# A change to a kernel

A Trainium2 kernel in raw Bass. Each change is traced through the code before it is run; then its result is given, and at the end why.

## The inputs

From the reference program:

~~~python
kernel_name = 'mk_vit_tower_d1_tok_img1024_r4_1e1252'
~~~

The reference program's inputs, by name, type and shape:

~~~text
x: float32 [8, 3, 256, 256]
L0_tok_scharr: float32 [2, 1, 3, 3]
L0_attn_norm1_w: float32 [256]
L0_attn_norm1_b: float32 [256]
L0_attn_norm2_w: float32 [256]
L0_attn_norm2_b: float32 [256]
L0_attn_wq: float32 [256, 256]
L0_attn_wk: float32 [256, 256]
L0_attn_wv: float32 [256, 256]
L0_attn_wo: float32 [256, 256]
L0_attn_w1: float32 [1024, 256]
L0_attn_b1: float32 [1024]
L0_attn_w2: float32 [256, 1024]
L0_attn_b2: float32 [256]
L0_attn_ls1: float32 [256]
L0_attn_ls2: float32 [256]
L0_ffn_gate_w: float32 [16, 256]
L0_ffn_w1: float32 [16, 128, 256]
L0_ffn_w3: float32 [16, 128, 256]
L0_ffn_w2: float32 [16, 256, 128]
L0_ffn_sw1: float32 [128, 256]
L0_ffn_sw3: float32 [128, 256]
L0_ffn_sw2: float32 [256, 128]
~~~

## The kernel

This version passes the check below. Parts that the changes do not touch are left out, as marked.

~~~python
from contextlib import ExitStack
import numpy as np
import concourse.bass as bass
from concourse import mybir
F32 = mybir.dt.float32
F32R = mybir.dt.float32r
I32 = mybir.dt.int32
BF16 = mybir.dt.bfloat16
ALU = mybir.AluOpType
ACT = mybir.ActivationFunctionType
AX = mybir.AxisListType
P = 128
NIMG, NCH, D = 8, 3, 256
T = 256
NT = T // P
KC = D // P
TILES = NIMG * NT
HEADS, HD = 16, 16
# ... lines 19 to 26 left out
NBLK = NIMG * T // BLK
BT = BLK // P
GRAY = (0.2989, 0.587, 0.114)
EPS = 1e-5
ROOT_BITS = float(0x5F3759DF)
MASKED = -1e30
NG = 4
# ... lines 34 to 46 stand in the diff
def build(nc, x, shift, scharr_rows, scharr, ident, ident16, mask0, mask1, rope_cos_t, rope_sin_t,
          wqkT, wvT, woT, ls1_rows, n1w, n1b, n2w, n2b, w1T, b1, w2T, b2_rows, ls2_rows,
          gateT, e13T, e2T, out):
    with ExitStack() as ctx:
        def sb(name, shape, dt=F32, until=ctx):
            return until.enter_context(nc.sbuf_tensor(name, shape, dt))
        def ps(name, shape):
            return ctx.enter_context(nc.psum_tensor(name, shape, F32))
        sem = {n: ctx.enter_context(nc.semaphore(n)) for n in STAGES}
# ... lines 56 to 59 left out
        wo = sb("wo", [P, KC, D])
        ls1 = sb("ls1", [P, D])
        ls2 = sb("ls2", [P, D])
        b2 = sb("b2", [P, D])
        norm_wb = sb("norm_wb", [P, 4, KC])
        w1 = sb("w1", [P, KC, FFN])
        b1c = sb("b1c", [P, FC])
        w2 = sb("w2", [P, FC, D])
        gate = sb("gate", [P, KC, EXPERTS])
        Hb = sb("Hb", [P, TILES, D])
        XT = sb("XT", [P, KC, NIMG * T], F32R)
        XTlow = sb("XTlow", [P, KC, NIMG * T], F32R)
        stats3 = sb("stats3", [P, 2, NT, 6])
        mv3 = sb("mv3", [P, 2, NT, 2])
        vars3 = sb("vars3", [P, 1, NT])
        root3 = sb("root3", [P, 3, 1, NT])
        with ExitStack() as phase:
            xin = sb("xin", [P, 2, NCH, NT, D], until=phase)
            gray = sb("gray", [P, 2, NT, D + 2], until=phase)
            halo = sb("halo", [3, 2, NT, D], until=phase)
            edge = sb("edge", [P, 2, NT, D], until=phase)
            xhat = sb("xhat", [P, NT, D], until=phase)
            hT = sb("hT", [P, KC, T], until=phase)
# ... lines 83 to 90 left out
            wqk = sb("wqk", [P, KC, 2 * D], until=phase)
            wv = sb("wv", [P, KC, D], until=phase)
# ... lines 93 to 95 left out
            QKT = sb("QKT", [P, 2, 2, PAIRS, T], F32R, phase)
# ... lines 97 to 100 left out
            AO = sb("AO", [P, 2, NT, D], until=phase)
            x1 = sb("x1", [P, 2, NT, D], until=phase)
            x2 = sb("x2", [P, NT, D], until=phase)
            aoT = sb("aoT", [P, KC, T], until=phase)
            wos = sb("wos", [P, NT, D], until=phase)
            xhat2 = sb("xhat2", [P, NT, D], until=phase)
            h2 = sb("h2", [P, KC, T], until=phase)
# ... lines 108 to 112 left out
            root2 = sb("root2", [P, 3, 1, NT], until=phase)
        w13 = sb("w13", [P, 2, KC, 2 * HID])
        we2 = sb("we2", [P, 2, D])
        w1high = sb("w1high", [P, KC, FFN], F32R)
        w1low = sb("w1low", [P, KC, FFN], F32R)
        w2high = sb("w2high", [P, FC, D], F32R)
        w2low = sb("w2low", [P, FC, D], F32R)
# ... lines 120 to 126 stand in the diff
        gatelow = sb("gatelow", [P, KC, EXPERTS], F32R)
        logitsT = sb("logitsT", [EXPERTS, BLK])
        gmax = sb("gmax", [P, BT])
        gsh = sb("gsh", [P, BT, EXPERTS])
        gexp = sb("gexp", [P, BT, EXPERTS + TOPK])
        top8 = sb("top8", [P, BT, 8])
        keys = sb("keys", [P, BT, 8])
# ... lines 134 to 138 left out
        w13high = sb("w13high", [P, 2, KC, 2 * HID], F32R)
        w13low = sb("w13low", [P, 2, KC, 2 * HID], F32R)
        we2high = sb("we2high", [P, 2, D], F32R)
        we2low = sb("we2low", [P, 2, D], F32R)
# ... lines 143 to 152 left out
        def wait_apart(eng, signal, value, carrier):
            eng.wait_ge(signal, value)
            if not isinstance(value, int):
                eng.sem_inc(carrier, 1)
# ... lines 157 to 161 left out
        later_constants = (
            (wo[:], woT), (ls1[:], ls1_rows), (norm_wb[:, 2], n2w), (norm_wb[:, 3], n2b),
            (w1[:], w1T), (b1c[:], b1), (w2[:], w2T), (b2[:], b2_rows), (ls2[:], ls2_rows), (gate[:], gateT))
        def at(n, count):
            return slice(n, n + count) if isinstance(n, int) else bass.ds(n, count)
        xv = x.rearrange("i c (t p) d -> p i c t d", p=P)
        ov = out.rearrange("i (t p) d -> p (i t) d", p=P)
        x_loaded = (sem["x_loaded0"], sem["x_loaded1"])
        halo_loaded = (sem["halo_loaded0"], sem["halo_loaded1"])
        w_loaded = (sem["w_loaded0"], sem["w_loaded1"])
# ... lines 172 to 178 stand in the diff
        @block.sync
        def _(sp):
            def load_x(i, u):
                w(sp, sem["gray_ready"], i - 1)
                for c in range(NCH):
                    sp.dma_start(xin[:, u, c], xv[:, at(i, 1), c].rearrange("p i t d -> p (i t) d")
                                 ).then_inc(x_loaded[u], 16)
            def load_halo(m, u):
                sp.wait_ge(sem["gray_ready"], m + 1)
                for t in range(NT):
                    row = gray[(0, P - 1)[t]:(1, P)[t], u, 1 - t, :]
                    shifts = bass.AP(tensor=row.tensor, offset=row.offset, ap=[row.ap[0], [1, 3], [1, D]])
# ... lines 191 to 205 left out
            for dst, src in later_constants:
                sp.dma_start(dst, src).then_inc(sem["const_b"], 16)
            def load_expert(e, u):
                w(sp, sem["we_low"], 2 * (e - 1))
                sp.dma_start(w13[:, u], e13T[:, at(e, 1)].rearrange("p e c h -> p (e c) h")).then_inc(w_loaded[u], 16)
                sp.dma_start(we2[:, u], e2T[:, at(e, 1)].rearrange("p e d -> p (e d)")).then_inc(w_loaded[u], 16)
            load_halo(1, 1)
            with sp.Fori(1, NIMG // 2) as j:
# ... lines 214 to 222 left out
            for b in range(NBLK):
                sp.wait_ge(sem["acc_ready"], CREDIT_ACC + BT * (NBLK * EXPERTS + b + 1))
                sp.dma_start(ov[:, BT * b:BT * b + BT], Hb[:, BT * b:BT * b + BT]).then_inc(sem["out_stored"], 16)
            sp.wait_ge(sem["out_stored"], 16 * NBLK)
        @block.gpsimd
        def _(pool):
            pool.sem_inc(sem["h2T_low"], CREDIT_LOW)
            pool.sem_inc(sem["base_ready"], CREDIT_LOW)
            pool.memset(halo_band[:], 0.0).then_inc(sem["memset_done"], 1)
            pool.memset(gray[:], 0.0).then_inc(sem["memset_done"], 1)
            pool.wait_ge(sem["memset_done"], 2)
            def make_gray(i, u):
                w(pool, sem["conv_done"], 2 * (i - 1))
                wait_apart(pool, x_loaded[u], 8 * NCH * (i - u) + 16 * NCH, sem["pool_carrier"])
# ... lines 237 to 245 stand in the diff
                w(pool, sem["rope_low"], 4 * (m - 1) + 2 * t + 2)
                pool.tensor_tensor(qkr[:, t], rcos[:, t], rsin[:, t], ALU.add).then_inc(sem["rope_ready"], 1)
            def rope_low(m, t):
                for qk, (high, low) in enumerate(((slice(0, 4, 2), slice(1, 4, 2)), (slice(0, 2), slice(2, 4)))):
                    pool.wait_ge(sem["rope_high"], 4 * m + 2 * t + qk + 1)
# ... lines 251 to 261 stand in the diff
                at_l = at(l * T, T)
                pool.tensor_tensor(XTlow[:, :, at_l], h2[:], XT[:, :, at_l].bitcast(F32), ALU.subtract
                                   ).then_inc(sem["h2T_low"], 1)
            def step(i, u, front, tail, gray_next):
                if gray_next:
                    make_gray(i + 2, u)
                if tail:
                    residual(i - 1, 1 - u)
                if front:
                    for t in range(NT):
                        rope_add(i + 1, t)
                    for t in range(NT):
# ... lines 274 to 286 stand in the diff
                step(2 * j + 2, 0, True, True, True)
            step(NIMG - 3, 1, True, True, True)
            step(NIMG - 2, 0, True, True, False)
            pool.wait_ge(sem["w1_high"], 1)
            pool.tensor_tensor(w1low[:], w1[:], w1high[:].bitcast(F32), ALU.subtract).then_inc(sem["w1_low"], 1)
            residual(NIMG - 2, 0)
            pool.wait_ge(sem["w2_high"], 1)
            pool.tensor_tensor(w2low[:], w2[:], w2high[:].bitcast(F32), ALU.subtract).then_inc(sem["w2_low"], 1)
            h2_low(NIMG - 2)
            pool.sem_inc(sem["hidden_low"], CREDIT_HIDDEN)
            def block_low(b, columns):
                for f in columns:
                    pool.wait_ge(sem["hidden_high"], FC * b + f + 1)
                    pool.tensor_tensor(Glow[:, f], gelu[:, f % 2], G[:, f].bitcast(F32), ALU.subtract
                                       ).then_inc(sem["hidden_low"], 1)
            block_low(0, range(0, 2))
            residual(NIMG - 1, 1)
            block_low(0, range(2, FC - 1))
            h2_low(NIMG - 1)
# ... lines 306 to 315 left out
            def hidden_low(n, q):
# ... lines 317 to 321 left out
            pool.sem_inc(sem["hid_low"], CREDIT_HID)
            hidden_low(0, 0)
            hidden_low(1, 1)
            with pool.Fori(0, EXPERTS // 2) as j:
                for q in range(2, 2 * NBLK + 2):
                    hidden_low(2 * NBLK * j + q, q)
                    if q % NBLK in (2, 3):
                        weights_low(2 * j + q // NBLK + 1, (q // NBLK + 1) % 2, q % NBLK - 2)
            for q in range(2, NBLK):
                hidden_low(NBLK * EXPERTS + q, q)
        @block.tensor
        def _(pe):
# ... lines 334 to 339 left out
            def conv(m, v):
# ... lines 341 to 343 left out
                for f in range(2):
                    for dx in range(3):
                        pe.matmul(Fb[f][:], band[:, f, dx], gray[:, v, :, dx:dx + D], start=(dx == 0), stop=False)
                    for t in range(NT):
                        mm = pe.matmul(Fb[f][:, t * D:t * D + D], halo_band[:, f, t],
                                       halo[:, v, t],
                                       start=False, stop=(t == NT - 1))
                    mm.then_inc(sem["conv_done"], 1)
            def turn(dst, src):
                for c in range(KC):
                    for t in range(NT):
                        mm = pe.transpose(dst[:, c * T + t * P:c * T + t * P + P], src[:, t, c * P:c * P + P], idf[:])
                return mm
            def project(dst, src, weights):
                for t in range(NT):
                    for c in range(KC):
                        mm = pe.matmul(dst[:, t * D:t * D + D], src[:, c, t * P:t * P + P], weights[:, c],
                                       start=(c == 0), stop=(c == KC - 1))
                return mm
            def norm_turn(m):
                pe.wait_ge(sem["xhat_ready"], NT * (m + 1))
                w(pe, sem["aoT_copied"], m - 1)
                turn(Fb[0], xhat).then_inc(sem["xT_done"], 1)
            def project_qk(m, t):
                if t == 0:
                    pe.wait_ge(sem["hT_ready"], KC * (m + 1))
                    w(pe, sem["wo_scaled"], m - 1)
                for c in range(KC):
                    mm = pe.matmul(Fb[1 - t][:], hT[:, c, t * P:t * P + P], wqk[:, c],
                                   start=(c == 0), stop=(c == KC - 1))
# ... lines 374 to 377 left out
            def turn_qk(m, n):
                t, qk, half = n // 4, n // 2 % 2, n % 2
# ... lines 380 to 382 left out
                if n == 1:
                    pe.wait_ge(sem["rope_terms"], 6 * m + 6)
                    w(pe, sem["h2_ready"], KC * (m - 1))
                if n >= 2:
                    pe.wait_ge(sem["qkT_dve"] if half else sem["qkT_act"], 4 * m + n // 2)
                for j in range(4):
                    heads = slice(8 * half + 2 * j, 8 * half + 2 * j + 2)
                    mm = pe.transpose(Fb[1 - half][:, j * P:j * P + P],
                                      qks[:, t, qk, heads].rearrange("p h a d -> p (h a d)").bitcast(F32), idf[:])
                mm.then_inc(sem["qkT_done"], 1)
            def heads_out(l, v, front):
                pe.wait_ge(sem["ao_ready"], NG * (l + 1))
                if front:
                    pe.wait_ge(sem["abs_ready"], 2 * (l + 3))
                else:
                    pe.wait_ge(sem["h2_ready"], KC * l)
                turn(Fb[0], AO[:, v]).then_inc(sem["aoT_done"], 1)
            def project_out(l):
                pe.wait_ge(sem["aoT_copied"], l + 1)
                project(Fb[1], aoT, wo).then_inc(sem["wo_done"], 1)
            def norm2_turn(l, front):
                pe.wait_ge(sem["xhat2_ready"], NT * (l + 1))
                if front:
                    pe.wait_ge(sem["rope_terms"], 6 * (l + 3))
                turn(Fb[0], xhat2).then_inc(sem["x2T_done"], 1)
            def scores(i, u, n):
# ... lines 409 to 418 left out
                m = (msk0 if k == 0 else msk1)[:].unsqueeze(1).broadcast_to([P, len(heads), keys])
                pe.matmul(S[k][:].rearrange("p (h k) -> p h k", k=keys), idb[:], m, start=True, stop=False)
                r = slice(ROWS * (g % 2), ROWS * (g % 2) + ROWS)
                for slot, j in enumerate(heads):
                    pair = 4 * (g // 2) + j
                    mm = pe.matmul(S[k][:, slot * keys:slot * keys + keys],
                                   QKT[r, u, 0, pair, 0:P] if k == 0 else QKT[r, u, 0, pair, P:T],
# ... lines 426 to 451 left out
            def step(i, u, front, tail):
                for n in range(UNITS):
# ... lines 454 to 456 left out
                    if front and n == 0:
                        conv(i + 1, 1 - u)
                    if tail and n == 1:
                        heads_out(i - 1, 1 - u, front)
                    if tail and n == 2:
                        project_out(i - 1)
                    if front and n == 4:
                        project_qk(i + 1, 0)
                        project_qk(i + 1, 1)
                    if front and n == 5:
                        project_v(i + 1)
                    if tail and n == 7:
                        norm2_turn(i - 1, front)
                    if front and n >= 8:
# ... lines 471 to 474 left out
                    if front and n == 3:
                        norm_turn(i + 1)
                if front:
# ... lines 478 to 480 left out
                if front:
                    scores(i + 1, 1 - u, 1)
            pe.wait_ge(sem["const_a"], 16 * len(first_constants))
            pe.wait_ge(sem["band_ready"], 6)
# ... lines 485 to 494 left out
            pe.wait_ge(sem["const_b"], 16 * len(later_constants))
            step(0, 0, True, False)
            with pe.Fori(0, (NIMG - 2) // 2) as j:
                step(2 * j + 1, 1, True, True)
                step(2 * j + 2, 0, True, True)
            step(NIMG - 1, 1, False, True)
            def hidden_layer(b, columns):
                for f in columns:
                    pe.wait_ge(sem["gelu_done"], CREDIT_GELU + FC * b + f - 3)
                    mm = in_parts(pe, bank[f % 4][:], (
                        ((part[:, c, f * P:f * P + P] for part in (w1high, w1low)),
# ... lines 506 to 512 stand in the diff
                    for t in range(2):
                        k = (2 * half + t) * P
                        mm = in_parts(pe, Y[half][:, t * D:t * D + D], [
                            ((part[:, f, k:k + P] for part in (G, Glow)),
                             (part[:, f] for part in (w2high, w2low)))],
                            f == 0 and t == 0, f == FC - 1 and t == 1)
                mm.then_inc(sem["ffn2_done"], 1)
            def turn_experts_input(b):
                for half in range(2):
                    pe.wait_ge(sem["xf_ready"], NT * (2 * b + half + 1))
                    if half == 0:
# ... lines 524 to 526 left out
                    turn(turn_bank[half], XF[:, half]).then_inc(sem["xfT_done"], 1)
            def gate_product(b):
                pe.wait_ge(sem["xfT_low"], 2 * b + 2)
                in_parts(pe, turn_bank[0][0:EXPERTS, :], (
                    ((part[:, c] for part in (gatehigh, gatelow)),
                     (part[:, c, at(b * BLK, BLK)] for part in (XT, XTlow))) for c in range(KC))
# ... lines 533 to 539 left out
            pe.wait_ge(sem["w1_low"], 1)
            pe.wait_ge(sem["exp_done"], UNITS * NIMG)
            pe.wait_ge(sem["pT_copied"], UNITS * NIMG)
            hidden_layer(0, range(0, 1))
            heads_out(NIMG - 1, 1, False)
            hidden_layer(0, range(1, 2))
            project_out(NIMG - 1)
            hidden_layer(0, range(2, FC - 1))
            norm2_turn(NIMG - 1, False)
            hidden_layer(0, range(FC - 1, FC))
            pe.wait_ge(sem["w2_low"], 1)
            pe.wait_ge(sem["ao_ready"], NG * NIMG)
# ... lines 552 to 554 left out
            pe.wait_ge(sem["h2T_low"], CREDIT_LOW + NIMG)
# ... lines 556 to 563 left out
            def moe_hidden(n, q, e):
# ... lines 565 to 568 left out
                for which in range(2):
                    mm = in_parts(pe, bank[2 * which + q % 2][:], (
                        ((part[:, u, c, which * HID:which * HID + HID] for part in (w13high, w13low)),
                         (part[:, c, b * BLK:b * BLK + BLK] for part in (XT, XTlow))) for c in range(KC)))
                mm.then_inc(sem["moe_h_done"], 1)
            def moe_out(n, q, e):
# ... lines 575 to 577 left out
                for half in range(2):
                    pe.wait_ge(sem["acc_ready"], CREDIT_ACC + BT * (n - 2) + 2 * half + 2)
                    for t in range(2):
                        k = (2 * half + t) * P
                        mm = in_parts(pe, bank[4 + 2 * (q % 2) + half][:, t * D:t * D + D], [
                            ((part[:, q % 2, k:k + P] for part in (hidhigh, hidlow)),
                             (part[:, q // NBLK] for part in (we2high, we2low)))])
                    mm.then_inc(sem["moe_out_done"], 1)
            moe_hidden(0, 0, 0)
            moe_hidden(1, 1, 0)
# ... lines 588 to 594 stand in the diff
                for q in range(2 * NBLK):
                    moe_hidden(2 * NBLK * j + q + 2, (q + 2) % (2 * NBLK), 2 * j + (q + 2) // NBLK)
                    moe_out(2 * NBLK * j + q, q, 2 * j + q // NBLK)
            for q in range(NBLK):
                if q + 2 < NBLK:
                    moe_hidden(NBLK * EXPERTS + q + 2, q + 2, EXPERTS)
                moe_out(NBLK * EXPERTS + q, q, EXPERTS)
        @block.scalar
        def _(act):
            def edges(m):
                w(act, sem["h_ready"], m)
                for f in range(2):
                    act.wait_ge(sem["conv_done"], 2 * m + f + 1)
                    act.activation(edge[:, f], Fb[f][:].rearrange("p (t d) -> p t d", t=NT), ACT.Abs,
                                   scale=0.5).then_inc(sem["abs_ready"], 1)
            def norm_copy(m):
                act.wait_ge(sem["xT_done"], m + 1)
                w(act, sem["v_done"], m)
                for c in range(KC):
                    act.activation(hT[:, c], Fb[0][:, c * T:c * T + T], ACT.Identity,
                                   scale=norm_wb[:, 0, c:c + 1], bias=norm_wb[:, 1, c:c + 1]).then_inc(sem["hT_ready"], 1)
            def v_copy(m, v):
                act.wait_ge(sem["v_done"], m + 1)
                w(act, sem["pv_done"], UNITS * (m - 1))
                act.activation(V[:, v, :, :, 0:HD], Fb[1][:].rearrange("p (t h d) -> p t h d", t=NT, h=HEADS),
                               ACT.Identity).then_inc(sem["v_ready"], 1)
            def rope_high(m, t):
                act.wait_ge(sem["rope_ready"], NT * m + t + 1)
                w(act, sem["qkT_done"], 8 * m)
                for qk, high in enumerate((slice(0, 4, 2), slice(0, 2))):
                    act.activation(qks[:, t, qk, :, high], qkr[:, t, qk].unsqueeze(2).broadcast_to([P, HEADS, 2, HD]),
                                   ACT.Identity).then_inc(sem["rope_high"], 1)
            def qkT_copy(m, v, n):
                t, qk = n // 4, n // 2 % 2
                act.wait_ge(sem["qkT_done"], 8 * m + n + 1)
                act.activation(QKT[:, v, qk, 0:4, t * P:t * P + P], Fb[1][:].rearrange("p (j k) -> p j k", j=4),
                               ACT.Identity).then_inc(sem["qkT_act"], 1)
            def ao_copy(l):
# ... lines 633 to 646 stand in the diff
                act.wait_ge(sem["negmax_ready"], UNITS * i + n + 1)
                w(act, sem["pT_done"], UNITS * i + n - 1)
                for h in range(heads):
                    a = act.activation(prob[:, n % 2, h * keys:h * keys + keys], S[k][:, h * keys:h * keys + keys],
                                       ACT.Exp, bias=negmax[:, u, n, h:h + 1])
                a.then_inc(sem["exp_done"], 1)
            def step(i, u, front, tail):
                exps(i, u, 0)
                for n in range(UNITS):
                    if n + 1 < UNITS:
                        exps(i, u, n + 1)
                    if front and n == 0:
                        edges(i + 1)
                    if tail and n == 1:
                        ao_copy(i - 1)
                    if front and n == 3:
# ... lines 663 to 672 stand in the diff
            edges(0)
            norm_copy(0)
            act.wait_ge(sem["ones_set"], 1)
            v_copy(0, 0)
            for t in range(NT):
                rope_high(0, t)
            for n in range(0, 8, 2):
                qkT_copy(0, 0, n)
            act.wait_ge(sem["const_b"], 16 * len(later_constants))
            step(0, 0, True, False)
            with act.Fori(0, (NIMG - 2) // 2) as j:
                step(2 * j + 1, 1, True, True)
                step(2 * j + 2, 0, True, True)
            act.wait_ge(sem["conv_done"], 2 * NIMG)
            act.wait_ge(sem["h_ready"], NIMG)
            act.wait_ge(sem["v_done"], NIMG)
            act.wait_ge(sem["rope_ready"], NT * NIMG)
            act.activation(w1high[:], w1[:], ACT.Identity).then_inc(sem["w1_high"], 1)
            act.activation(w2high[:], w2[:], ACT.Identity).then_inc(sem["w2_high"], 1)
            step(NIMG - 1, 1, False, True)
            def hidden_layer(b, columns):
                for f in columns:
                    act.wait_ge(sem["ffn1_done"], FC * b + f + 1)
                    act.wait_ge(sem["hidden_low"], CREDIT_HIDDEN + FC * b + f - 1)
                    act.activation(gelu[:, f % 2], bank[f % 4][:], ACT.Gelu, bias=b1c[:, f:f + 1]
                                   ).then_inc(sem["gelu_done"], 1)
                    act.wait_ge(sem["gelu_done"], CREDIT_GELU + FC * b + f + 1)
                    act.activation(G[:, f], gelu[:, f % 2], ACT.Identity).then_inc(sem["hidden_high"], 1)
            def experts_input(b, half):
                r = 2 * b + half
                act.wait_ge(sem["xfT_done"], r + 1)
                act.activation(XT[:, :, at(r * T, T)], turn_bank[half][:].rearrange("p (c k) -> p c k", c=KC),
                               ACT.Identity).then_inc(sem["xfT_copied"], 1)
            def gate_copy(b):
                act.wait_ge(sem["gateT_done"], b + 1)
                w(act, sem["gate_done"], b)
                act.activation(logitsT[:], turn_bank[0][0:EXPERTS, :], ACT.Identity).then_inc(sem["gateT_copied"], 1)
            def gate_exp(b):
                act.wait_ge(sem["gate_shift"], b + 1)
                act.activation(gexp[:, :, 0:EXPERTS], gsh[:], ACT.Exp).then_inc(sem["gate_exp"], 1)
            act.sem_inc(sem["gelu_done"], CREDIT_GELU)
            act.wait_ge(sem["pv_done"], UNITS * NIMG)
            hidden_layer(0, range(0, 1))
# ... lines 716 to 721 stand in the diff
            act.activation(w13high[:, 0], w13[:, 0], ACT.Identity).then_inc(sem["we_high"], 1)
            act.activation(we2high[:, 0], we2[:, 0], ACT.Identity).then_inc(sem["we_high"], 1)
            with act.Fori(1, NBLK) as b:
                hidden_layer(b, range(0, FC - 1))
                experts_input(b - 1, 0)
                experts_input(b - 1, 1)
                hidden_layer(b, range(FC - 1, FC))
# ... lines 729 to 734 left out
            def hidden_high(n, q):
# ... lines 736 to 738 left out
                act.activation(hidhigh[:, q % 2], hid[:, q % 2], ACT.Identity).then_inc(sem["hid_high"], 1)
            def weights_high(e, u):
                act.wait_ge(w_loaded[u], 16 * (e - u) + 32)
                act.wait_ge(sem["moe_out_done"], CREDIT_OUT + 2 * NBLK * (e - 1))
                act.activation(w13high[:, u], w13[:, u], ACT.Identity).then_inc(sem["we_high"], 1)
                act.activation(we2high[:, u], we2[:, u], ACT.Identity).then_inc(sem["we_high"], 1)
# ... lines 745 to 749 left out
            hidden_high(0, 0)
            hidden_high(1, 1)
            gate_exp(NBLK - 1)
            with act.Fori(0, EXPERTS // 2) as j:
                for q in range(2, 2 * NBLK + 2):
                    gated(2 * NBLK * j + q, q)
                    hidden_high(2 * NBLK * j + q, q)
                    if q % NBLK == 2:
                        weights_high(2 * j + q // NBLK + 1, (q // NBLK + 1) % 2)
            for q in range(2, NBLK):
                gated(NBLK * EXPERTS + q, q)
                hidden_high(NBLK * EXPERTS + q, q)
        @block.vector
        def _(dve):
# ... lines 764 to 769 left out
            def inverse_root(v, r, m, done):
                y, a, b = r[:, 0], r[:, 1], r[:, 2]
                dve.tensor_scalar(y.bitcast(I32), v.bitcast(I32), -0.5, ROOT_BITS, ALU.mult, ALU.add
                                  ).then_inc(done, 1)
                for it in range(3):
                    dve.wait_ge(done, 10 * m + 3 * it + 1)
                    dve.scalar_tensor_tensor(out=a, in0=v, scalar=-0.5, in1=y, op0=ALU.mult, op1=ALU.mult
                                             ).then_inc(done, 1)
                    dve.wait_ge(done, 10 * m + 3 * it + 2)
                    dve.tensor_tensor(b, a, y, ALU.mult).then_inc(done, 1)
                    dve.wait_ge(done, 10 * m + 3 * it + 3)
                    dve.scalar_tensor_tensor(out=y, in0=b, scalar=1.5, in1=y, op0=ALU.add, op1=ALU.mult
                                             ).then_inc(done, 1)
                dve.wait_ge(done, 10 * m + 10)
            def tile_of(buf, m):
                return lambda t: buf[:, at(NT * m + t, 1)].rearrange("p a d -> p (a d)")
            def edge_sum(m):
                dve.wait_ge(sem["abs_ready"], 2 * (m + 1))
                dve.tensor_tensor(Hb[:, at(NT * m, NT)], edge[:, 0], edge[:, 1], ALU.add).then_inc(sem["h_ready"], 1)
                wait_apart(dve, sem["h_ready"], m + 1, sem["dve_carrier"])
                norm_stats(0, m, tile_of(Hb, m), sem["stats1"], sem["mv1"])
            def first_norms(m):
                v = mv[:, 0, :, 1]
                dve.wait_ge(sem["mv1"], NT * (m + 1))
                dve.tensor_scalar(vars1[:, 0], v, EPS, None, ALU.add).then_inc(sem["vars1"], 1)
                dve.tensor_scalar(vars1[:, 1], v, 1.0 + EPS, EPS * EPS, ALU.mult, ALU.add
# ... lines 796 to 798 left out
            def normalize_tokens(m, v):
                w(dve, sem["x2_ready"], m - 1)
                for t in range(NT):
                    dve.tensor_scalar(x1[:, v, t], tile_of(Hb, m)(t), mv[:, 0, t, 0:1],
                                      root1[:, 0, 0, t:t + 1], ALU.subtract, ALU.mult).then_inc(sem["x1_ready"], 1)
            def normalize_first(m):
                w(dve, sem["xT_done"], m)
                for t in range(NT):
                    dve.tensor_scalar(xhat[:, t], tile_of(Hb, m)(t), mv[:, 0, t, 0:1],
                                      root1[:, 0, 1, t:t + 1], ALU.subtract, ALU.mult).then_inc(sem["xhat_ready"], 1)
            def rope(m, t):
# ... lines 810 to 812 left out
                half = HD // 2
                cos = cosT[:, t].unsqueeze(2).broadcast_to([P, 2, HEADS, HD])
                sin = sinT[:, t].unsqueeze(2).broadcast_to([P, 2, HEADS, HD])
                dve.tensor_tensor(rcos[:, t], qk, cos, ALU.mult).then_inc(sem["rope_terms"], 1)
                dve.tensor_tensor(rsin[:, t, :, :, 0:half], qk[:, :, :, half:HD], sin[:, :, :, 0:half], ALU.mult
                                  ).then_inc(sem["rope_terms"], 1)
                dve.tensor_tensor(rsin[:, t, :, :, half:HD], qk[:, :, :, 0:half], sin[:, :, :, half:HD], ALU.mult
# ... lines 820 to 825 left out
            def scale_out(l):
                dve.wait_ge(sem["wo_done"], l + 1)
                dve.tensor_tensor(wos[:], Fb[1][:].rearrange("p (t d) -> p t d", t=NT),
                                  ls1[:].unsqueeze(1).broadcast_to([P, NT, D]), ALU.mult).then_inc(sem["wo_scaled"], 1)
            def second_stats(l):
                wait_apart(dve, sem["x2_ready"], l + 1, sem["dve_carrier"])
                norm_stats(1, l, lambda t: x2[:, t], sem["stats2"], sem["mv2"])
            def second_norm(l):
                dve.wait_ge(sem["mv2"], NT * (l + 1))
                dve.tensor_scalar(vars2[:, 0], mv[:, 1, :, 1], EPS, None, ALU.add).then_inc(sem["vars2"], 1)
                dve.wait_ge(sem["vars2"], l + 1)
                inverse_root(vars2[:], root2, l, sem["root2"])
                for t in range(NT):
                    dve.tensor_scalar(xhat2[:, t], x2[:, t], mv[:, 1, t, 0:1], root2[:, 0, 0, t:t + 1],
                                      ALU.subtract, ALU.mult).then_inc(sem["xhat2_ready"], 1)
# ... lines 841 to 850 left out
            def divide(i, u, g):
# ... lines 852 to 855 left out
                dve.tensor_tensor(ao, Ov[:, :, :, 0:HD], rinv[:, g].unsqueeze(3).broadcast_to([P, NT, 4, HD]),
                                  ALU.mult).then_inc(sem["ao_ready"], 1)
            def step(i, u, front, tail):
                for n in range(UNITS):
# ... lines 860 to 864 left out
                    if front and n == 0:
                        edge_sum(i + 1)
                    if front and n == 1:
                        first_norms(i + 1)
                    if front and n == 1:
                        normalize_first(i + 1)
                    if tail and n == 2:
                        scale_out(i - 1)
                    if tail and n == 3:
                        second_stats(i - 1)
                    if front and n in (4, 5):
                        rope(i + 1, n - 4)
                    if tail and n == 5:
                        second_norm(i - 1)
                    if front and n == 9:
                        normalize_tokens(i + 1, 1 - u)
                    if front and n >= 8:
                        qkT_copy(i + 1, 1 - u, 2 * (n - 8) + 1)
                if front:
                    row_max(i + 1, 1 - u, 0)
# ... lines 885 to 890 stand in the diff
                    dve.wait_ge(sem["band_part"], 6 * dy)
                for f in range(2):
                    for dx in range(3):
                        tap = schr[:, 9 * f + 3 * dy + dx:9 * f + 3 * dy + dx + 1]
                        o = band[:, f, dx]
                        done = sem["band_ready"] if dy == 2 else sem["band_part"]
                        if dy == 0:
                            dve.tensor_scalar(o, shf[:, dy], tap, None, ALU.mult).then_inc(done, 1)
                        else:
                            dve.scalar_tensor_tensor(out=o, in0=shf[:, dy], scalar=tap, in1=o,
                                                     op0=ALU.mult, op1=ALU.add).then_inc(done, 1)
# ... lines 902 to 912 left out
            dve.wait_ge(sem["const_b"], 16 * len(later_constants))
            step(0, 0, True, False)
            with dve.Fori(0, (NIMG - 2) // 2) as j:
                step(2 * j + 1, 1, True, True)
                step(2 * j + 2, 0, True, True)
            step(NIMG - 1, 1, False, True)
            scale_out(NIMG - 1)
            second_stats(NIMG - 1)
            second_norm(NIMG - 1)
# ... lines 922 to 934 stand in the diff
                for t in range(NT):
                    dve.bn_stats(stats3[:, half, t], tile_of(Hb, r)(t)).then_inc(sem["stats3"], 1)
                wait_apart(dve, sem["stats3"], NT * (r + 1), sem["dve_carrier"])
                for t in range(NT):
                    dve.bn_aggr(mv3[:, half, t], stats3[:, half, t]).then_inc(sem["mv3"], 1)
                dve.wait_ge(sem["mv3"], NT * (r + 1))
                dve.tensor_scalar(vars3[:, 0], mv3[:, half, :, 1], EPS, None, ALU.add).then_inc(sem["vars3"], 1)
                dve.wait_ge(sem["vars3"], r + 1)
                inverse_root(vars3[:], root3, r, sem["root3"])
                w(dve, sem["xfT_done"], 2 * b + half - 1)
                for t in range(NT):
                    dve.tensor_scalar(XF[:, half, t], tile_of(Hb, r)(t), mv3[:, half, t, 0:1],
                                      root3[:, 0, 0, t:t + 1], ALU.subtract, ALU.mult).then_inc(sem["xf_ready"], 1)
            def low_part(b, half):
                r = 2 * b + half
                dve.wait_ge(sem["xfT_copied"], r + 1)
                tokens = at(r * T, T)
                dve.tensor_tensor(XTlow[:, :, tokens], turn_bank[half][:].rearrange("p (c k) -> p c k", c=KC),
                                  XT[:, :, tokens].bitcast(F32), ALU.subtract).then_inc(sem["xfT_low"], 1)
            logits = gate_bank[:, 0:BT * EXPERTS].rearrange("p (k e) -> p k e", e=EXPERTS)
            def gate_shift(b):
# ... lines 956 to 959 left out
                dve.tensor_tensor(gsh[:], logits, gmax[:].unsqueeze(2).broadcast_to([P, BT, EXPERTS]),
                                  ALU.subtract).then_inc(sem["gate_shift"], 1)
            def combine(b):
# ... lines 963 to 967 left out
                dve.tensor_reduce(tsum[:], top8[:, :, 0:TOPK], AX.X, ALU.add).then_inc(sem["sum_ready"], 1)
# ... lines 969 to 973 left out
                dve.wait_ge(sem["replaced"], BT * (b + 1))
                dve.scalar_tensor_tensor(out=pick[:], in0=repl[:, :, 0:EXPERTS], scalar=-8.0,
                                         in1=gexp[:, :, 0:EXPERTS], op0=ALU.is_lt, op1=ALU.mult
                                         ).then_inc(sem["picked"], 1)
                dve.wait_ge(sem["picked"], b + 1)
                dve.wait_ge(sem["inv_ready"], b + 1)
                dve.tensor_tensor(comb[:, 0:EXPERTS, at(BT * b, BT)].rearrange("p e k -> p k e"), pick[:],
# ... lines 981 to 987 stand in the diff
            for k in range(TOPK):
                dve.memset(gexp[:, :, EXPERTS + k:EXPERTS + k + 1], -1.0 - k).then_inc(sem["keys_set"], 1)
                dve.memset(keys[:, :, TOPK + k:TOPK + k + 1], -1.0 - k).then_inc(sem["keys_set"], 1)
            dve.wait_ge(sem["keys_set"], 9)
            output_rows(0, 0)
            output_rows(0, 1)
            with dve.Fori(1, NBLK) as b:
                low_part(b - 1, 0)
# ... lines 996 to 1003 stand in the diff
                dve.tensor_tensor(hid[:, q % 2], silu[:, q % 2], bank[2 + q % 2][:], ALU.mult
                                  ).then_inc(sem["prod_ready"], 1)
            def accumulate(n, q, e):
                for t in range(BT):
                    if t % 2 == 0:
                        dve.wait_ge(sem["moe_out_done"], CREDIT_OUT + 2 * n + t // 2 + 1)
                    k = BT * (q % NBLK) + t
                    y = bank[4 + 2 * (q % 2) + t // 2][:, (t % 2) * D:(t % 2) * D + D]
                    dve.wait_ge(sem["acc_ready"], CREDIT_ACC + BT * (n - 1) + t)
                    dve.scalar_tensor_tensor(out=Hb[:, k], in0=y,
                                             scalar=comb[:, at(e, 1), k:k + 1].rearrange("p a b -> p (a b)"),
                                             in1=Hb[:, k], op0=ALU.mult, op1=ALU.add).then_inc(sem["acc_ready"], 1)
# ... lines 1016 to 1021 left out
            dve.sem_inc(sem["acc_ready"], CREDIT_ACC)
# ... lines 1023 to 1030 left out
def kernel(**inputs):
# ... lines 1032 to 1037 left out
    def rows(a):
        return np.ascontiguousarray(np.broadcast_to(a, (P, a.size)))
    def columns(a):
        return np.ascontiguousarray(a.reshape(-1, P).T)
# ... lines 1042 to 1049 left out
    angle = np.outer(np.arange(T, dtype=np.float32), inv_freq.astype(np.float32)).astype(np.float32)
# ... lines 1051 to 1061 left out
    arrays = {
# ... lines 1063 to 1065 left out
        "wqkT": chunks(np.concatenate([f[a + "wq"].T, f[a + "wk"].T], 1)), "wvT": chunks(f[a + "wv"].T),
        "woT": chunks(f[a + "wo"].T), "ls1_rows": rows(f[a + "ls1"]),
        "n1w": columns(f[a + "norm1_w"]), "n1b": columns(f[a + "norm1_b"]),
        "n2w": columns(f[a + "norm2_w"]), "n2b": columns(f[a + "norm2_b"]),
        "w1T": chunks(f[a + "w1"].T), "b1": columns(f[a + "b1"]), "w2T": chunks(f[a + "w2"].T),
        "b2_rows": rows(f[a + "b2"]), "ls2_rows": rows(f[a + "ls2"]), "gateT": chunks(f["L0_ffn_gate_w"].T),
        "e13T": np.ascontiguousarray(e13.reshape(EXPERTS + 1, KC, P, 2 * HID).transpose(2, 0, 1, 3)),
# ... lines 1073 to 1077 left out
    result = nc.dram_tensor("result", (NIMG, T, D), F32, kind="ExternalOutput").ap()
# ... lines 1079 to 1081 left out
~~~

## The check

Each version is built for the chip and then run in the instruction-level simulator with its race detector on. The run must end, and the outputs must be finite and agree with the reference within bounds. A version can fail by a data race, a semaphore race, a deadlock, NaN or inf, wrong values, a read of memory that it has not written, or a refusal by the build. The simulator fills memory that was never written with NaN and refuses most reads of bytes that still belong to an earlier tile.

## Change 1, to the kernel above

~~~diff
--- before.py
+++ after.py
@@ -34,13 +34,13 @@
 UNITS = 3 * NG
 STAGES = """
 x_loaded0 x_loaded1 halo_loaded0 halo_loaded1 halo_band_loaded filter_loaded const_a const_b w_loaded0 w_loaded1 memset_done pool_carrier dve_carrier pe_carrier ones_set
-gray_part gray_ready band_part band_ready conv_done abs_ready h_ready
+gray_first gray_part gray_ready band_part band_ready conv_done abs_ready h_ready
 stats1 mv1 vars1 root1 x1_ready xhat_ready
 xT_done hT_ready qk_done v_done rope_terms rope_ready rope_high rope_low v_ready qkT_done qkT_act qkT_dve
 scores_done negmax_ready exp_done pT_done pT_copied pv_done recip_ready ao_ready
-aoT_done aoT_copied wo_done wo_scaled x2_ready base_ready
+aoT_done aoT_copied wo_done wo_scaled x2_ready base_part base_ready bias_scaled
 stats2 mv2 vars2 root2 xhat2_ready x2T_done h2_ready h2T_ready h2T_low
-w1_high w1_low w2_high w2_low ffn1_done gelu_done hidden_high hidden_low ffn2_done ffn_bias ffn_scaled h3_ready stats3 mv3 vars3 root3 xf_ready
+w1_high w1_low w2_high w2_low ffn1_done gelu_done hidden_high hidden_low ffn2_done ffn_scaled h3_ready stats3 mv3 vars3 root3 xf_ready
 xfT_done xfT_copied xfT_low gate_high gate_low gateT_done gateT_copied gate_done gate_max gate_shift gate_exp top_ready keys_set keys_ready replaced picked
 sum_ready inv_ready combine_ready we_high we_low moe_h_done silu_done prod_ready hid_high hid_low moe_out_done acc_ready out_stored
 """.split()
@@ -120,7 +120,6 @@
         G = sb("G", [P, FC, BLK], F32R)
         Glow = sb("Glow", [P, FC, BLK], F32R)
         gelu = sb("gelu", [P, 2, BLK])
-        fb = sb("fb", [P, 2, 2, D])
         fs = sb("fs", [P, 2, 2, D])
         XF = sb("XF", [P, 2, NT, D])
         gatehigh = sb("gatehigh", [P, KC, EXPERTS], F32R)
@@ -172,7 +171,7 @@
         Y = [bank[4], bank[5]]
         turn_bank = [bank[6], bank[7]]
         gate_bank = bank[7]
-        CREDIT_GELU, CREDIT_BIAS = 4, 2
+        CREDIT_GELU, CREDIT_SCALED = 4, 2
         CREDIT_PROD, CREDIT_OUT, CREDIT_ACC = 2, 4, 8
         CREDIT_HIDDEN, CREDIT_HID, CREDIT_LOW = 2, 2, 1
         block = ctx.enter_context(nc.Block())
@@ -237,9 +236,9 @@
                 g = gray[:, u, :, 1:D + 1]
                 for c in range(NCH):
                     pool.tensor_scalar(xin[:, u, c], xin[:, u, c], GRAY[c], None, ALU.mult).then_inc(sem["gray_part"], 1)
-                pool.wait_ge(sem["gray_part"], 4 * i + 3)
+                pool.wait_ge(sem["gray_part"], 4 * i - 1)
                 pool.tensor_tensor(g, xin[:, u, 0], xin[:, u, 1], ALU.add).then_inc(sem["gray_part"], 1)
-                pool.wait_ge(sem["gray_part"], 4 * i + 4)
+                pool.wait_ge(sem["gray_part"], 4 * i)
                 pool.tensor_tensor(g, g, xin[:, u, 2], ALU.add).then_inc(sem["gray_ready"], 1)
             def rope_add(m, t):
                 pool.wait_ge(sem["rope_terms"], 3 * (NT * m + t + 1))
@@ -251,11 +250,14 @@
                     pool.tensor_tensor(qks[:, t, qk, :, low], qkr[:, t, qk].unsqueeze(2).broadcast_to([P, HEADS, 2, HD]),
                                        qks[:, t, qk, :, high].bitcast(F32), ALU.subtract).then_inc(sem["rope_low"], 1)
             def residual(l, u):
+                h = Hb[:, at(NT * l, NT)]
+                pool.tensor_tensor(h, h, b2[:].unsqueeze(1).broadcast_to([P, NT, D]), ALU.add
+                                   ).then_inc(sem["base_part"], 1)
                 pool.wait_ge(sem["wo_scaled"], l + 1)
                 pool.wait_ge(sem["base_ready"], CREDIT_LOW + l)
                 pool.tensor_tensor(x2[:], wos[:], x1[:, u], ALU.add).then_inc(sem["x2_ready"], 1)
                 pool.wait_ge(sem["x2_ready"], l + 1)
-                h = Hb[:, at(NT * l, NT)]
+                wait_apart(pool, sem["base_part"], l + 1, sem["pool_carrier"])
                 pool.tensor_tensor(h, h, x2[:], ALU.add).then_inc(sem["base_ready"], 1)
             def h2_low(l):
                 pool.wait_ge(sem["h2T_ready"], l + 1)
@@ -274,13 +276,17 @@
                         rope_low(i + 1, t)
                 if tail:
                     h2_low(i - 1)
-            make_gray(0, 0)
             pool.memset(V[:], 1.0).then_inc(sem["ones_set"], 1)
+            pool.wait_ge(sem["gray_first"], NCH)
+            pool.sem_inc(sem["gray_ready"], 1)
             make_gray(1, 1)
             for t in range(NT):
                 rope_add(0, t)
             for t in range(NT):
                 rope_low(0, t)
+            pool.wait_ge(sem["const_b"], 16 * len(later_constants))
+            pool.tensor_tensor(b2[:], b2[:], ls2[:], ALU.mult).then_inc(sem["bias_scaled"], 1)
+            pool.wait_ge(sem["bias_scaled"], 1)
             step(0, 0, True, False, True)
             with pool.Fori(0, (NIMG - 4) // 2) as j:
                 step(2 * j + 1, 1, True, True, True)
@@ -506,7 +512,7 @@
                          (part[:, c, at(b * BLK, BLK)] for part in (XT, XTlow))) for c in range(KC)))
                     mm.then_inc(sem["ffn1_done"], 1)
             def output_layer(b, half):
-                pe.wait_ge(sem["ffn_bias"], CREDIT_BIAS + 2 * b + half - 1)
+                pe.wait_ge(sem["ffn_scaled"], CREDIT_SCALED + 2 * b + half - 1)
                 for f in range(FC):
                     if half == 0:
                         pe.wait_ge(sem["hidden_low"], CREDIT_HIDDEN + FC * b + f + 1)
@@ -588,7 +594,7 @@
             turn_experts_input(NBLK - 1)
             gate_product(NBLK - 1)
             turn_gate(NBLK - 1)
-            pe.wait_ge(sem["ffn_bias"], CREDIT_BIAS + 2 * NBLK)
+            pe.wait_ge(sem["ffn_scaled"], CREDIT_SCALED + 2 * NBLK)
             pe.wait_ge(sem["gate_shift"], NBLK)
             pe.sem_inc(sem["moe_out_done"], CREDIT_OUT)
             with pe.Fori(0, EXPERTS // 2) as j:
@@ -633,14 +639,15 @@
                 act.wait_ge(sem["aoT_done"], l + 1)
                 act.activation(aoT[:], Fb[0][:].rearrange("p (c k) -> p c k", c=KC), ACT.Identity
                                ).then_inc(sem["aoT_copied"], 1)
+            def h2_high(l):
+                act.wait_ge(sem["h2_ready"], KC * (l + 1))
+                act.activation(XT[:, :, at(l * T, T)], h2[:], ACT.Identity).then_inc(sem["h2T_ready"], 1)
             def norm2_copy(l):
                 act.wait_ge(sem["x2T_done"], l + 1)
                 act.wait_ge(sem["h2T_low"], CREDIT_LOW + l)
                 for c in range(KC):
                     act.activation(h2[:, c], Fb[0][:, c * T:c * T + T], ACT.Identity,
                                    scale=norm_wb[:, 2, c:c + 1], bias=norm_wb[:, 3, c:c + 1]).then_inc(sem["h2_ready"], 1)
-                act.wait_ge(sem["h2_ready"], KC * (l + 1))
-                act.activation(XT[:, :, at(l * T, T)], h2[:], ACT.Identity).then_inc(sem["h2T_ready"], 1)
             def exps(i, u, n):
                 k = n % 3
                 heads, keys = (4, P) if k == 0 else (2, 2 * P)
@@ -663,10 +670,12 @@
                         norm_copy(i + 1)
                     if front and n == 5:
                         v_copy(i + 1, 1 - u)
+                    if front and n in (6, 7):
+                        rope_high(i + 1, n - 6)
                     if tail and n == 7:
                         norm2_copy(i - 1)
-                    if front and n in (6, 7):
-                        rope_high(i + 1, n - 6)
+                    if tail and n == 10:
+                        h2_high(i - 1)
                     if front and n >= 8:
                         qkT_copy(i + 1, 1 - u, 2 * (n - 8))
             act.wait_ge(sem["const_a"], 16 * len(first_constants))
@@ -716,6 +725,7 @@
             ao_copy(NIMG - 1)
             hidden_layer(0, range(1, FC - 1))
             norm2_copy(NIMG - 1)
+            h2_high(NIMG - 1)
             hidden_layer(0, range(FC - 1, FC))
             act.activation(gatehigh[:], gate[:], ACT.Identity).then_inc(sem["gate_high"], 1)
             act.wait_ge(w_loaded[0], 32)
@@ -885,6 +895,14 @@
                 divide(i, u, NG - 1)
                 if front:
                     row_max(i + 1, 1 - u, 1)
+            dve.wait_ge(sem["memset_done"], 2)
+            dve.wait_ge(x_loaded[0], 16 * NCH)
+            g = gray[:, 0, :, 1:D + 1]
+            dve.tensor_scalar(g, xin[:, 0, 0], GRAY[0], None, ALU.mult).then_inc(sem["gray_first"], 1)
+            for c in (1, 2):
+                dve.wait_ge(sem["gray_first"], c)
+                dve.scalar_tensor_tensor(out=g, in0=xin[:, 0, c], scalar=GRAY[c], in1=g, op0=ALU.mult, op1=ALU.add
+                                         ).then_inc(sem["gray_first"], 1)
             dve.wait_ge(sem["filter_loaded"], 16 * len(filters))
             for dy in range(3):
                 if dy:
@@ -922,13 +940,9 @@
             def output_rows(b, half):
                 r = 2 * b + half
                 dve.wait_ge(sem["ffn2_done"], r + 1)
-                y = fb[:, half]
-                dve.tensor_tensor(y, Y[half][:].rearrange("p (t d) -> p t d", t=2),
-                                  b2[:].unsqueeze(1).broadcast_to([P, 2, D]), ALU.add).then_inc(sem["ffn_bias"], 1)
-                dve.wait_ge(sem["ffn_bias"], CREDIT_BIAS + r + 1)
-                dve.tensor_tensor(fs[:, half], y, ls2[:].unsqueeze(1).broadcast_to([P, 2, D]),
-                                  ALU.mult).then_inc(sem["ffn_scaled"], 1)
-                dve.wait_ge(sem["ffn_scaled"], r + 1)
+                dve.tensor_tensor(fs[:, half], Y[half][:].rearrange("p (t d) -> p t d", t=2),
+                                  ls2[:].unsqueeze(1).broadcast_to([P, 2, D]), ALU.mult).then_inc(sem["ffn_scaled"], 1)
+                dve.wait_ge(sem["ffn_scaled"], CREDIT_SCALED + r + 1)
                 h = Hb[:, at(2 * r, 2)]
                 dve.tensor_tensor(h, h, fs[:, half], ALU.add).then_inc(sem["h3_ready"], 1)
                 wait_apart(dve, sem["h3_ready"], r + 1, sem["dve_carrier"])
@@ -981,7 +995,7 @@
                                   tinv[:].unsqueeze(2).broadcast_to([P, BT, EXPERTS]), ALU.mult
                                   ).then_inc(sem["combine_ready"], 1)
                 dve.wait_ge(sem["combine_ready"], b + 1)
-            dve.sem_inc(sem["ffn_bias"], CREDIT_BIAS)
+            dve.sem_inc(sem["ffn_scaled"], CREDIT_SCALED)
             dve.sem_inc(sem["prod_ready"], CREDIT_PROD)
             dve.wait_ge(sem["base_ready"], CREDIT_LOW + NIMG)
             dve.memset(comb[:, EXPERTS], 1.0).then_inc(sem["keys_set"], 1)
@@ -996,8 +1010,8 @@
                 low_part(b - 1, 1)
                 gate_shift(b - 1)
                 output_rows(b, 0)
+                output_rows(b, 1)
                 combine(b - 1)
-                output_rows(b, 1)
             def product(n, q):
                 dve.wait_ge(sem["silu_done"], n + 1)
                 dve.wait_ge(sem["hid_low"], CREDIT_HID + n - 1)
~~~

### Trace

1. The diff in order.
 - STAGES: adds `gray_first`, `base_part`, `bias_scaled`; drops `ffn_bias`.
 - SBUF: drops `fb` (2*2*256*4 = 4096 bytes per partition).
 - Credits: `CREDIT_BIAS` becomes `CREDIT_SCALED`, 2.
 - Pool `make_gray`: the `gray_part` thresholds drop by 4.
 - Pool `residual`: adds `b2` to `Hb` first, with `base_part`.
 - Pool prologue: image 0 is no longer grayed there; `gray_ready` is raised after `gray_first`; `b2` is multiplied by `ls2` in place.
 - PE: two waits move to `ffn_scaled`.
 - ACT: `h2_high` is split off and run at n == 10; `rope_high` goes ahead of `norm2_copy`.
 - Vector: image 0 is grayed in the prologue; `output_rows` loses its bias add; `combine(b - 1)` follows both `output_rows`.

2. Semaphores: three names come and one goes, so two more. The Trainium skill's overview gives 256 per core, and the printed STAGES list holds about a hundred.

3. `make_gray` counts. Each call adds four to `gray_part`: three multiplies and one add. Calls now begin at i = 1. For i = 1 the count goes 0 to 3, and the wait is 4*1-1 = 3; after the add it is 4, and the wait is 4. For i = 4 the start is 12, with waits 15 and 16. For i = 7 the start is 24, with waits 27 and 28. Exact.

4. Gray of image 0 on Vector. `dve.wait_ge(sem["memset_done"], 2)` orders the zeroing of `gray`, and `x_loaded[0]` at 48 orders the three loads of 16. The operands are [P, 2, 256] float32, all in SBUF from partition 0. The in-place steps wait for `gray_first` 1 and 2. Pool waits for 3, then does `sem_inc(sem["gray_ready"], 1)`. Could `load_x(2, 0)` overwrite `xin[:, 0]` under a Vector read? It needs `gray_ready` >= 1, which follows `gray_first` 3, which follows the last read. The same chain keeps later increments of `x_loaded0` behind the Vector wait. `make_gray(2, 0)` rewrites `gray[:, 0]` only after `conv_done` >= 2. Its load wait is 8*3*2+48 = 96, which two loads of 48 reach, so the shared count still holds.

5. `gray_ready` order: both contributions come from Pool, the bare increment first and that of `make_gray(1, 1)` later, so 1 means image 0 and 2 means image 1. Pool raises `memset_done` before it waits on Vector, so no cycle forms there.

6. The `b2` scaling. Pool waits for `const_b` at 160, the whole of ten loads, so no partial count can pass. SP issues these after lines left out, and `load_halo(1, 1)` after them needs only `gray_ready` 2, raised by Pool earlier. `ls2` is only read. `bias_scaled` is waited for before the first residual. The only printed Vector read of `b2` is removed. The algebra holds: Hb + b2*ls2 + x2 + Y*ls2 equals the former sum.

7. The unguarded early write. Question: `residual(l, u)` writes tile `l` of `Hb` before `wo_scaled`; can Vector still be reading it? The last early readers are `normalize_first(l)` and `normalize_tokens(l)`, the latter in Vector step l-1 at n == 9.
 - l = 0, Pool step 1: Pool has passed `rope_add(1, 1)`, which needs `rope_terms` >= 12, from Vector step 0 n == 5. `normalize_tokens(0)` must stand in the omitted prologue, since step(0) normalizes only image 1.
 - l = 3, Pool step 4: Pool has passed `rope_add(4, 1)` in step 3, needing 30, from Vector step 3 n == 5. `normalize_tokens(3)` was in step 2.
 - l = 6: Pool has passed `rope_terms` 48 from Vector step 6; the reader was in step 5.
 - l = 7: no rope follows. Pool has passed `hidden_high` 1 and 2 in `block_low(0, range(0, 2))`. These follow `ffn1_done`, which PE raises only after `exp_done` >= 96; the exponentials need `negmax_ready` of step 7, and Vector computes those after step 6 n == 9.
 The PSUM page calls Vector's queue strict FIFO, so each later completion covers the read.

8. Within `residual`, the second add waits for `x2_ready` l+1 and `base_part` l+1; one `base_part` increment falls per image, so for l = 0, 3, 7 the values are 1, 4, 8. `wait_apart` adds the carrier increment for loop values, the form already used after `w(pool, ...)` in `make_gray`. The GPSIMD page's warning about unsynchronized cores is met by the wait. `x2_ready` still reaches Vector before the final Hb add, and `second_norm` reads only `x2`.

9. ACT reorder. `rope_high(i + 1, 1)` now precedes `norm2_copy(i - 1)`. It needs Pool's `rope_add`, which needs Vector's rope at n == 5 and `residual(i - 1)`; neither needs `norm2_copy`. `h2_high` waits for KC*(l+1) and raises `h2T_ready` once, so Pool's `h2_low(l)` wait of l+1 holds. Can Pool stall ACT before n == 10? The copies at n == 8 and 9 need `rope_low(i + 1)`, which Pool issues before `h2_low(i - 1)`, so no cycle. `norm2_copy(l + 1)` rewrites `h2` only after `h2T_low` 1+l+1, so after `h2_low(l)`, which itself followed `h2_high(l)`. The final call for image 7 is added explicitly.

10. `ffn_scaled` counts. Credit 2. PE needs 2+r-1 for r = 2b+half: r = 0 asks 1, r = 2 asks 3 (one row group read, r = 0), and the last asks 2+2*NBLK-2. This frees `Y[half]` exactly two groups later. Vector waits for 2+r+1 before reading `fs`, its own increment. The multiply has one PSUM input and one SBUF input, legal by the PSUM page. The PE wait of 2+2*NBLK releases banks 4 and 5 as before.

11. `combine` after `output_rows(b, 1)`. `XF[:, 1]` is free, since `low_part(b - 1, 1)` has already waited on the copies. `gate_exp(b)` waits for `gate_shift(b)`, issued in the next trip after `combine(b - 1)`, so `gexp` is safe. Does `output_layer(b, 1)` on PE need `combine(b - 1)`? The PE loop, lines 556 to 563, is left out; the printed body of `output_layer` shows no such wait.

12. Removing `fb` lowers every later buffer by 4096 bytes, over memory that phase buffers used. `fs` and `XF` are written after `base_ready` 1+8. `gatehigh` and `w13high` are written by ACT late, perhaps before `h2_low(7)` ends; `h2` stands near the end of the phase list, and the shift moves the new buffers lower, away from it. Omitted sizes prevent an exact sum.

13. Weighing: every printed count agrees, and the riskiest access, the early `Hb` add, is closed by `rope_terms` in `rope_add` and, for image 7, by PE's `exp_done` wait. What remains is the unseen overlay and the PE loop. A pass is forecast.

Verdict before the run: it passes the check (chance of passing: 83 in 100).

### Result

The version passed the check.

## Why change 1 passed

A near version failed with a semaphore race:

~~~text
SemaphoreRace: Pool (I-214) increments semaphore 117:gray_ready from 1 to 2 and is not ordered after SP (I-76)'s wait for it >= 1, which can be met by DVE (I-3665) (incremented it to 1) and also by this update: on hardware the wait may pass after either.
~~~

From that version to this one:

~~~diff
--- before.py
+++ after.py
@@ -251,13 +251,13 @@
                                        qks[:, t, qk, :, high].bitcast(F32), ALU.subtract).then_inc(sem["rope_low"], 1)
             def residual(l, u):
+                h = Hb[:, at(NT * l, NT)]
+                pool.tensor_tensor(h, h, b2[:].unsqueeze(1).broadcast_to([P, NT, D]), ALU.add
+                                   ).then_inc(sem["base_part"], 1)
                 pool.wait_ge(sem["wo_scaled"], l + 1)
                 pool.wait_ge(sem["base_ready"], CREDIT_LOW + l)
                 pool.tensor_tensor(x2[:], wos[:], x1[:, u], ALU.add).then_inc(sem["x2_ready"], 1)
                 pool.wait_ge(sem["x2_ready"], l + 1)
-                h = Hb[:, at(NT * l, NT)]
-                pool.tensor_tensor(h, h, x2[:], ALU.add).then_inc(sem["base_part"], 1)
-                pool.wait_ge(sem["base_part"], l + 1)
-                pool.tensor_tensor(h, h, b2[:].unsqueeze(1).broadcast_to([P, NT, D]), ALU.add
-                                   ).then_inc(sem["base_ready"], 1)
+                wait_apart(pool, sem["base_part"], l + 1, sem["pool_carrier"])
+                pool.tensor_tensor(h, h, x2[:], ALU.add).then_inc(sem["base_ready"], 1)
             def h2_low(l):
                 pool.wait_ge(sem["h2T_ready"], l + 1)
@@ -278,4 +278,6 @@
                     h2_low(i - 1)
             pool.memset(V[:], 1.0).then_inc(sem["ones_set"], 1)
+            pool.wait_ge(sem["gray_first"], NCH)
+            pool.sem_inc(sem["gray_ready"], 1)
             make_gray(1, 1)
             for t in range(NT):
@@ -901,5 +903,5 @@
                 dve.wait_ge(sem["gray_first"], c)
                 dve.scalar_tensor_tensor(out=g, in0=xin[:, 0, c], scalar=GRAY[c], in1=g, op0=ALU.mult, op1=ALU.add
-                                         ).then_inc(sem["gray_first"] if c == 1 else sem["gray_ready"], 1)
+                                         ).then_inc(sem["gray_first"], 1)
             dve.wait_ge(sem["filter_loaded"], 16 * len(filters))
             for dy in range(3):
~~~

The easiest place to break was `gray_ready`, since image 0's graying moved to Vector while image 1's stayed on Pool. SP waits on thresholds: `load_halo` asks for `m + 1`, `load_x` for `i - 1`. A count of 1 must mean image 0.

In the near version Vector's last step raised `gray_ready` itself. Pool's `make_gray(1, 1)` waits for `x_loaded[1]` at 48 and its own `gray_part` 3 and 4; none of these is fed by Vector's graying. Pool could therefore supply the first increment. The message says so: SP (I-76) waits for >= 1, and DVE (I-3665) or Pool (I-214) can meet it. I-214 is likely the final add of `make_gray(1, 1)`; I-76 is likely a halo or image load. On such a schedule SP could read image 0's buffers too early (not run).

Now Vector raises only `gray_first`. Pool runs `pool.wait_ge(sem["gray_first"], NCH)`, then `pool.sem_inc(sem["gray_ready"], 1)`, and only then `make_gray(1, 1)`. The increments come from one queue in image order, so 1 always follows Vector's third step. The deciding rule, that a wait must not be able to pass on either of two increments that nothing orders between themselves, is drawn from the message and the repair: the changed lines add no wait of Pool on SP, but Pool's second increment now always follows the first.

The early `Hb` add is also ordered: `rope_add` waits for `rope_terms` 12, 30 and 48 before `residual` of images 0, 3 and 6.

On a chip. No chip run of this version is shown, and a pass in the simulator leaves that open.

The trace in hindsight. Step 5 decided it: "both contributions come from Pool, the bare increment first". Step 4 supports it with the chain through `gray_first` 3. Recounted: `gray_part` waits 3/4, 15/16 and 27/28; `const_b` 160; `x_loaded0` 96; `ffn_scaled` 1, 3 and 2*NBLK; all agree. Step 7 assumed `normalize_tokens(0)` stands in an omitted prologue, and steps 11 and 12 rested on the unseen PE loop and omitted buffer sizes; the pass settles these doubts for the simulator only.

To carry over. When the first round of a counted stage moves to another engine, check that its increment of the shared semaphore cannot be overtaken by the next round's increment from the old engine. Forwarding it through the old engine's queue, after a wait on a separate semaphore, keeps each count tied to one image.
